# A change to a kernel

A Trainium2 kernel in Tile. Each change is traced through the code before it is run; then its result is given, and at the end why.

## The inputs

From the reference program:

~~~python
kernel_name = 'mk_adj_resnorm_d2_adj_128_c4e846'
def setup_inputs(seed: int = 0):
    np.random.seed(seed)
    _w = jnp.asarray
    def _rec_inputs():
        import jax
        import jax.numpy as jnp
        _gk = jax.random.key(seed)
        x = -0.0003929 + 0.9999 * jax.random.normal(jax.random.fold_in(_gk, 1), (16, 1024, 128), jnp.float32)
        _a = jax.random.bernoulli(jax.random.fold_in(_gk, 2), 0.015625, (1024, 1024))
        _a = jnp.logical_or(_a, jnp.swapaxes(_a, -1, -2))
        _a = jnp.logical_or(_a, jnp.eye(1024, dtype=bool))
        _af = _a.astype(jnp.float32)
        _af = _af * jax.random.uniform(jax.random.fold_in(_gk, 3), (1024, 1024), jnp.float32, 0.05, 0.00012207)
        adj = _af
        return x, adj
    x, adj = _rec_inputs()
    def _L0_gnn_setup():
        import jax, jax.numpy as jnp
        import numpy as np
        key = jax.random.key(seed)
        k1, k2, k3, k4 = jax.random.split(key, 4)
        B, N, F_in, F_out = (16, 8192, 128, 128)
        x = jax.random.normal(k1, (B, N, F_in), dtype=jnp.float32)
        adj = jax.random.uniform(k2, (N, N), dtype=jnp.float32) / N
        stdv = 1.0 / np.sqrt(F_in)
        weight = jax.random.uniform(k3, (F_in, F_out), dtype=jnp.float32, minval=-stdv, maxval=stdv)
        bias = jax.random.uniform(k4, (F_out,), dtype=jnp.float32, minval=-stdv, maxval=stdv)
        return {'x': x, 'adj': adj, 'weight': weight, 'bias': bias}
    _L0_gnn_all = _L0_gnn_setup()
    _L0_gnn_in = {k: v for k, v in _L0_gnn_all.items() if k in ('weight', 'bias', )}
    del _L0_gnn_all
    def _L1_gnn_setup():
        import jax, jax.numpy as jnp
        import numpy as np
        B, N, D = (32, 1024, 128)
        TIME_STEP = 5
        key = jax.random.key(seed)
        ks = jax.random.split(key, 12)
        s2 = 1.0 / np.sqrt(2 * D)
        s1 = 1.0 / np.sqrt(D)
        return {'input': jax.random.normal(ks[0], (B, N, D), jnp.float32), 'in_matrix': jax.random.uniform(ks[1], (N, N), jnp.float32), 'out_matrix': jax.random.uniform(ks[2], (N, N), jnp.float32), 'w3_w': jax.random.normal(ks[3], (D, 2 * D), jnp.float32) * s2, 'w3_b': jnp.zeros((D,), jnp.float32), 'u3_w': jax.random.normal(ks[4], (D, D), jnp.float32) * s1, 'u3_b': jnp.zeros((D,), jnp.float32), 'w4_w': jax.random.normal(ks[5], (D, 2 * D), jnp.float32) * s2, 'w4_b': jnp.zeros((D,), jnp.float32), 'w5_w': jax.random.normal(ks[6], (D, 2 * D), jnp.float32) * s2, 'w5_b': jnp.zeros((D,), jnp.float32), 'u5_w': jax.random.normal(ks[7], (D, D), jnp.float32) * s1, 'u5_b': jnp.zeros((D,), jnp.float32), 'time_step': TIME_STEP}
    _L1_gnn_all = _L1_gnn_setup()
    _L1_gnn_in = {k: v for k, v in _L1_gnn_all.items() if k in ('w3_w', 'w3_b', 'u3_w', 'u3_b', 'w4_w', 'w4_b', 'w5_w', 'w5_b', 'u5_w', 'u5_b', )}
    del _L1_gnn_all
    return {
        "x": x,
        "adj": adj,
        "L0_gnn_weight": _L0_gnn_in["weight"],
        "L0_gnn_bias": _L0_gnn_in["bias"],
        "L1_gnn_w3_w": _L1_gnn_in["w3_w"],
        "L1_gnn_w3_b": _L1_gnn_in["w3_b"],
        "L1_gnn_u3_w": _L1_gnn_in["u3_w"],
        "L1_gnn_u3_b": _L1_gnn_in["u3_b"],
        "L1_gnn_w4_w": _L1_gnn_in["w4_w"],
        "L1_gnn_w4_b": _L1_gnn_in["w4_b"],
        "L1_gnn_w5_w": _L1_gnn_in["w5_w"],
        "L1_gnn_w5_b": _L1_gnn_in["w5_b"],
        "L1_gnn_u5_w": _L1_gnn_in["u5_w"],
        "L1_gnn_u5_b": _L1_gnn_in["u5_b"],
    }
~~~

## The kernel

This version passes the check below. Parts that the changes do not touch are left out, as marked.

~~~python
from collections import deque
from contextlib import ExitStack, nullcontext
import concourse.bass as bass
import concourse.tile as tile
from concourse import mybir
from concourse.bass import ts
from concourse.masks import make_identity
from concourse._compat import with_exitstack
F32 = mybir.dt.float32
AF = mybir.ActivationFunctionType
ALU = mybir.AluOpType
EPS = 1e-5
STEPS = 5
QUAD = 4
@with_exitstack
def kernel_body(
    ctx: ExitStack,
    tc: tile.TileContext,
    x: bass.AP,
    adj: bass.AP,
    w0: bass.AP,
    b0: bass.AP,
# ... lines 23 to 33 left out
):
    nc = tc.nc
    B, N, D = x.shape
    P = 128
    C = N // P
    HALF = N // 2
    QT = N // 4
    SQ = 32
    CH = C // 2
    assert D == P and N == 1024 and B % QUAD == 0
    NQ = B // QUAD
    PSUM = bass.MemoryType.PSUM
    const = ctx.enter_context(tc.tile_pool(name="const", bufs=1))
    work = ctx.enter_context(tc.tile_pool(name="work", bufs=1))
    dram = ctx.enter_context(tc.tile_pool(name="dram", bufs=1, space=bass.MemoryType.DRAM))
    ps_m = ctx.enter_context(tc.tile_pool(name="ps_m", bufs=1, space=PSUM))
    rows = const.tile([P, QUAD, N], F32, name="rows")
    hid = const.tile([P, QUAD, N], F32, name="hid")
    agg = const.tile([P, QUAD, N], F32, name="agg")
    tsum = const.tile([P, 4, 2, HALF], F32, name="tsum")
    first = const.tile([P, 2, N], F32, name="first")
    hvs = const.tile([P, 2, HALF], F32, name="hvs")
    inner = [const.tile([P, 4, 2, QT], F32, name=f"inner{i}") for i in range(2)]
    ypad = [const.tile([P, N], F32, name=f"ypad{i}") for i in range(2)]
    z_of = [tsum[:, i].rearrange("p k x -> p (k x)") for i in (1, 0)]
    rh_of = [tsum[:, i].rearrange("p k x -> p (k x)") for i in (2, 3)]
    saved = dram.tile([B, P, N], F32, name="saved")
    turned = [dram.tile([16, P, 64], F32, name=f"turned{i}") for i in range(3)]
    closing = [dram.tile([16, P, 64], F32, name=f"closing{i}") for i in range(QUAD)]
    hidden = [dram.tile([16, P, 64], F32, name=f"hidden{i}") for i in range(QUAD)]
    seeded = [ps_m.tile([P, HALF], F32, name=f"seeded{i}") for i in range(2)]
    pb = ps_m.tile([P, HALF], F32, name="pb")
    turns = [0]
    def bank(name, i=None):
        if i is None:
            i = turns[0]
            turns[0] = (i + 1) % 3
        return ps_m.tile([P, HALF], F32, tag=f"g{i}", name=name)
    def as_rows(b, src):
        return src[b].rearrange("(p c) d -> p c d", c=C)
    def chunked(t):
        return t.rearrange("p (c d) -> p c d", c=C)
    def chunk_cols(t, c):
        return t.rearrange("p (n q c) -> p n c q", n=4, c=2)[:, c // 2, c % 2]
    def load(q, dst, src_of, ks=range(QUAD)):
        for k in ks:
            nc.sync.dma_start(dst[:, k], src_of(q * QUAD + k))
    def x_rows(b):
        return x[b].rearrange("(p c) d -> p (c d)", c=C)
    def saved_rows(b):
        return saved[b]
    queues = (nc.sync, nc.scalar)
# ... lines 86 to 94 left out
    power = const.tile([P, C], F32, name="power")
    nc.vector.memset(power, -0.5)
    warm = const.tile([P, 1], F32, name="warm")
    nc.scalar.copy(warm, power[:, :1])
    ident = const.tile([P, P], F32, name="ident")
    make_identity(nc, ident)
    blk = [const.tile([P, 2, CH, HALF], F32, name=f"a{i}") for i in range(2)]
    s1 = const.tile([P, CH, HALF], F32, name="s1")
    s2 = const.tile([P, CH, HALF], F32, name="s2")
    s4 = const.tile([P, CH, HALF], F32, name="s4")
    outer = {
        1: blk[0][:, 0], 2: blk[0][:, 1], 3: s4, 4: blk[1][:, 1], 5: s1, 6: s2, 7: blk[1][:, 0],
    }
    e12 = const.tile([P, 2, 4, 2, QT], F32, name="e12")
    extra = {n: const.tile([P, 3, 2, QT], F32, name=f"e{n}") for n in range(3, 8)}
    extra.update({1: e12[:, 0], 2: e12[:, 1]})
    def quarter(n, i, j):
        return outer[n][:, 2 * j : 2 * j + 2, ts(i, QT)]
    left = {}
    for n in outer:
        e = extra[n]
        left[n] = {
            1: quarter(n, 0, 0), 2: quarter(n, 0, 1), 3: e[:, 2], 4: quarter(n, 1, 1),
            5: e[:, 0], 6: e[:, 1], 7: e[:, 3] if n < 3 else quarter(n, 1, 0),
        }
    def left_sums(a11, a12, a21, a22, s1, s2, s3, s4, put=lambda op: op):
        put(nc.vector.tensor_add(s1, a21, a22))
        put(nc.vector.tensor_sub(s2, s1, a11))
        put(nc.vector.tensor_sub(s4, a12, s2))
        return put(nc.vector.tensor_sub(s3, a11, a21))
    def inner_left(n, *put):
        lt = left[n]
        left_sums(lt[1], lt[2], quarter(n, 1, 0), lt[4], lt[5], lt[6], lt[7], lt[3], *put)
    def inner_left_12():
        a = [[blk[0][:, :, 2 * j : 2 * j + 2, ts(i, QT)] for j in range(2)] for i in range(2)]
        return left_sums(*a[0], *a[1], e12[:, :, 0], e12[:, :, 1], e12[:, :, 3], e12[:, :, 2])
    def turn_adj(c):
        cols = raws[c].rearrange("p (q k) -> p k q", k=C)
        i, at = divmod(c, CH)
        for j in range(2):
            pt = bank(f"pt_adj_{c}_{j}")
            pt3 = pt.rearrange("p (k q) -> p k q", k=CH)
            for k in range(CH):
                op = nc.tensor.transpose(pt3[:, k, :], cols[:, j * CH + k, :], ident)
                if c < CH:
                    tc.keep_in_program_order(op)
            dst = blk[i][:, j, :, ts(at, P)]
            if j == 0 and i == 0:
                nc.vector.tensor_copy(dst, pt3)
            else:
                nc.scalar.copy(dst, pt3)
    for t in (pb, *seeded):
        for k in range(CH):
            nc.tensor.matmul(t[:, ts(k, P)], ident, ident, start=(k == 0), stop=True,
                             skip_group_check=True)
    for c in range(CH):
        turn_adj(c)
    last_left = inner_left_12()
    w0_sb = const.tile([P, D], F32, name="w0_sb")
    b0_bc = const.tile([P, D], F32, name="b0_bc")
    bias = const.tile([P, 8], F32, name="bias")
    bz = const.tile([P, 1], F32, name="bz")
    br = const.tile([P, 1], F32, name="br")
    bh = const.tile([P, 1], F32, name="bh")
    w_t = {n: const.tile([P, D], F32, name=f"{n}_t") for n in ("w3", "w4", "w5", "u3", "u5")}
    def layer0_weights():
        nc.sync.dma_start(w0_sb, w0)
        nc.sync.dma_start(b0_bc, bass.AP(tensor=b0.tensor, offset=b0.offset, ap=[[0, P], [1, D]]))
    raw_of = {
        "w3": (w3_w, hvs[:, 0, : 2 * D]), "w4": (w4_w, hvs[:, 0, 2 * D :]),
        "w5": (w5_w, hvs[:, 1, : 2 * D]), "u3": (u3_w, hvs[:, 1, 2 * D : 3 * D]),
        "u5": (u5_w, hvs[:, 1, 3 * D :]),
    }
    def load_layer1_weights():
        for j, v in enumerate((w3_b, w4_b, w5_b, u3_b, u5_b)):
            nc.sync.dma_start(bias[:, j : j + 1], v[:, None])
        for w, raw in raw_of.values():
            nc.sync.dma_start(raw, w)
    def layer1_weights():
        tc.keep_in_program_order(nc.vector.tensor_add(bz, bias[:, 0:1], bias[:, 3:4]))
        tc.keep_in_program_order(nc.vector.tensor_add(br, bias[:, 1:2], bias[:, 3:4]))
        tc.keep_in_program_order(nc.vector.tensor_add(bh, bias[:, 2:3], bias[:, 4:5]))
        for w, raw in raw_of.values():
            if w.shape[1] == 2 * D:
                tc.keep_in_program_order(
                    nc.vector.tensor_add(raw[:, :D], raw[:, :D], raw[:, D : 2 * D])
                )
    def turn_weights():
        for name, (_, raw) in raw_of.items():
            pt = bank(f"pt_{name}")
            tc.keep_in_program_order(nc.tensor.transpose(pt[:, :P], raw[:, :D], ident))
            nc.vector.tensor_copy(w_t[name], pt[:, :P])
    def layernorm(y, tag, store, now=False):
        n = y.shape[1]
        stats = work.tile([P, C, 6], F32, tag="stats", bufs=2, name=f"stats_{tag}")
        mv = work.tile([P, C, 2], F32, tag="mv", bufs=3, name=f"mv_{tag}")[:, :n]
        for c in range(n + 1):
            if c < n:
                pin(nc.vector.bn_stats(stats[:, c, :], y[:, c, :]))
            if c > 0:
                last_stats[0] = pin(nc.vector.bn_aggr(mv[:, c - 1, :], stats[:, c - 1, :]))
        rstd = work.tile([P, C], F32, tag="rstd", bufs=6, name=f"rstd_{tag}")[:, :n]
        shift = work.tile([P, C], F32, tag="shift", bufs=6, name=f"shift_{tag}")[:, :n]
        if now in (True, "DVE"):
            pin(nc.vector.tensor_scalar(rstd, mv[:, :, 1], EPS, None, ALU.add))
            pin(nc.vector.tensor_scalar(shift, mv[:, :, 0], -1.0, None, ALU.mult))
            nc.gpsimd.tensor_tensor(rstd, rstd, power[:, :n], ALU.pow)
            if now != "DVE":
                nc.gpsimd.tensor_tensor(shift, shift, rstd, ALU.mult)
        else:
            nc.gpsimd.tensor_scalar(rstd, mv[:, :, 1], EPS, None, ALU.add)
            nc.gpsimd.tensor_tensor(rstd, rstd, power[:, :n], ALU.pow)
            nc.gpsimd.tensor_tensor(shift, mv[:, :, 0], rstd, ALU.mult)
            nc.gpsimd.tensor_scalar(shift, shift, -1.0, None, ALU.mult)
        def apply(c):
            return nc.scalar.activation(
                y[:, c, :], y[:, c, :], AF.Identity,
                bias=shift[:, c : c + 1], scale=rstd[:, c : c + 1],
            )
        def put():
            nc.sync.dma_start(store, y)
        if now == "DVE":
            def step():
                for c in range(n):
                    pin(nc.vector.tensor_scalar(
                        y[:, c, :], y[:, c, :], shift[:, c : c + 1], rstd[:, c : c + 1],
                        ALU.add, ALU.mult,
                    ))
                put()
            return step
        elif now is True:
            for c in range(n):
                pin(apply(c))
            pin(nc.scalar.dma_start(store, y))
        else:
            for c in range(n):
                waiting.append((slot[0], lambda c=c: tc.keep_in_program_order(apply(c))))
            waiting.append((slot[0], put))
    last_stats, closed = [None], [None]
    waiting = deque()
    slot = [0]
    def drain(n, age=14, time=0):
        slot[0] += time
        while waiting and n > 0 and slot[0] - waiting[0][0] >= age:
            waiting.popleft()[1]()
            n -= 1
    def inner_sums(xs, dst):
        yield nc.vector.tensor_sub(dst[0], xs(0, 1), xs(0, 0))
        yield nc.vector.tensor_sub(dst[1], xs(1, 1), dst[0])
        yield nc.vector.tensor_sub(dst[2], xs(1, 1), xs(0, 1))
        yield nc.vector.tensor_sub(dst[3], xs(1, 0), dst[1])
    def blocks_of(src, ns):
        if ns in ((1, 2), (3,)):
            v = src.rearrange("p b (h j x) -> p b h j x", h=2, j=2)
            if ns == (1, 2):
                return lambda j, k: v[:, k, :, j]
            return lambda j, k: v[:, 2 + k, 1:2, j]
        at = {(6, 7): slice(1, 3), (5, 4): slice(0, 4, 3)}[ns]
        return lambda j, k: tsum[:, at, k, ts(j, QT)]
    def sums_of(src, ns, pinned=False):
        t = inner[0 if ns in ((1, 2), (6, 7)) else 1]
        for op in inner_sums(blocks_of(src, ns), [t[:, i, : len(ns)] for i in range(4)]):
            if pinned:
                tc.keep_in_program_order(op)
        return op
    def first_sums(src):
        return inner_sums(blocks_of(src, (1, 2)), [inner[0][:, i] for i in range(4)])
    def outer_sums(src, early=True, late=True, pinned=False):
        lo, hi = src[:, 0:2], src[:, 2:4]
        put = tc.keep_in_program_order if pinned else lambda op: op
        if early:
            put(nc.vector.tensor_sub(tsum[:, 2], hi[:, :, HALF:], hi[:, :, :HALF]))
            op = put(nc.vector.tensor_add(tsum[:, 1], tsum[:, 2], lo[:, :, :HALF]))
        if late:
            nc.vector.tensor_sub(tsum[:, 0], hi[:, :, :HALF], lo[:, :, :HALF])
            op = nc.vector.tensor_sub(tsum[:, 3], lo[:, :, HALF:], tsum[:, 1])
        return op
    def behind_closing():
        return tc.issue_after(closed[0].ins) if closed[0] else nullcontext()
    def chain(tag, src, turned, ns, results, hooks, order=(1, 5, 6, 2, 7, 3, 4)):
        xs = blocks_of(src, ns)
        t = inner[0 if ns in ((1, 2), (6, 7)) else 1]
        w = len(ns) * QT
        right = {
            1: xs(0, 0), 2: xs(1, 0), 3: xs(1, 1), 4: t[:, 3], 5: t[:, 0], 6: t[:, 1], 7: t[:, 2],
        }
        def chunk(a, o, c):
            form = "p (d c) -> p c d" if turned else "p (c d) -> p c d"
            return right[a][:, o].rearrange(form, c=2)[:, c]
        def flat(t):
            return t[:, :w].rearrange("p (o q) -> p o q", o=len(ns))
        pa = ps_m.tile([P, HALF], F32, tag="a", name=f"pa_{tag}")
        pc = ps_m.tile([P, HALF], F32, tag="c", name=f"pc_{tag}")
        fa, fb, fc = flat(pa), flat(pb), flat(pc)
        x11, x12, x21, x22 = results(0, 0), results(0, 1), results(1, 0), results(1, 1)
        after = {
            1: lambda: nc.scalar.copy(fb, fa),
            5: lambda: nc.scalar.copy(x22, fc),
            6: lambda: nc.scalar.copy(x12, fb),
            2: lambda: nc.scalar.copy(x11, fa),
            7: lambda: nc.vector.tensor_add(x22, fb, x22),
            3: lambda: nc.vector.tensor_add(x12, fc, x12),
            4: lambda: nc.scalar.copy(x21, fb),
        }
        bank_of = {1: pa, 2: pa, 5: pc, 3: pc, 6: pb, 7: pb, 4: pb}
        for item in order:
            for hook in hooks.get(item, ()):
                hook()
            a, part = item if isinstance(item, tuple) else (item, range(len(ns)))
            for o in part:
                n = ns[o]
                for c in range(2):
                    product = nc.tensor.matmul(
                        bank_of[a][:, ts(o, QT)], chunk(a, o, c), left[n][a][:, c, :],
                        start=(a in (1, 5) and o == 0 and c == 0), stop=(c == 1),
                        skip_group_check=True,
                    )
                    if turned and a in (5, 6, 2) and ns in ((1, 2), (3,)) and o == c == 0:
                        tc.keep_in_program_order(product)
                    if item != a or (ns == (5, 4) and a == 4):
                        tc.keep_in_program_order(product)
            if o < len(ns) - 1:
                continue
            with tc.high_priority(), behind_closing():
                after[a]()
            drain(2 if len(ns) == 2 else 1, time=len(ns))
        for hook in hooks.get("end", ()):
            hook()
    def aggregate(tag, src, hooks, turned=True):
        c12 = agg[:, 2:4, :HALF]
        def two(t):
            return t.rearrange("p (k n) -> p k n", k=2)
        def into(t):
            v = t.rearrange("p o (k i n) -> p o k i n", k=2, i=2)
            return lambda i, k: v[:, :, k, i]
        chain(f"12_{tag}", src, turned, (1, 2), into(first), hooks.get(12, {}))
        if turned:
            sums_of(src, (3,), True)
            outer = outer_sums(src, True, False, True)
        inner_67 = sums_of(src, (6, 7), turned)
        with tc.issue_after(inner_67.ins) if turned else nullcontext():
            if turned:
                outer_sums(src, False)
            nc.vector.tensor_add(agg[:, 0:2, :HALF], two(first[:, 0]), two(first[:, 1]))
        with tc.issue_after(outer.ins) if turned else nullcontext():
            chain(
                f"3_{tag}", src, turned, (3,), lambda i, k: agg[:, 2 + k : 3 + k, ts(i, QT)],
                hooks.get(3, {}),
            )
        sums_of(src, (5, 4))
        p6, p7, p5, p4 = (src[:, k] for k in range(4))
        chain(f"67_{tag}", src, turned, (6, 7), into(src[:, 0:2]), hooks.get(67, {}))
        nc.vector.tensor_add(p6, p6, first[:, 0])
        nc.vector.tensor_add(p7, p7, p6)
        nc.vector.tensor_add(c12, c12, two(p6))
        chain(
            f"54_{tag}", src, turned, (5, 4), into(src[:, 2:4]), hooks.get(54, {}),
            order=(1, 5, 6, 2, 7, (3, (0,)), 4, (3, (1,))),
        )
        for dst, a, b in ((0, p7, p4), (1, p7, p4), (2, p7, p5), (3, p7, p5)):
            cols = ts(dst % 2, HALF)
            nc.vector.tensor_add(agg[:, dst, HALF:], a[:, cols], b[:, cols])
            if dst >= 2:
                nc.vector.tensor_add(agg[:, dst, :HALF], agg[:, dst, :HALF], p5[:, cols])
    def seed_bias():
        for po in seeded:
            with tc.high_priority():
                tc.keep_in_program_order(nc.scalar.copy(
                    po.rearrange("p (k d) -> p k d", k=CH),
                    b0_bc[:, None, :].broadcast_to([P, CH, D]),
                ))
    def project(q, k, y):
        b = q * QUAD + k
        y = chunked(y)
        for h in range(2):
# ... lines 370 to 379 left out
    def pin(ins):
        return tc.keep_in_program_order(ins) if strict[0] else ins
    in_order = tc.keep_in_program_order
    UNITS = [(k, h if k < 3 else 1 - h) for k in range(QUAD) for h in range(2)]
    part_of = [0, 1, 2]
    next_sums = [None]
    pus = {}
    def gate_first(tag, u, part=None, seed=True):
        k, h = UNITS[u]
        pu = bank(f"pu_{tag}_{k}_{h}", part if part is None else part_of[part])
        in_order(nc.tensor.matmul(
            pu, w_t["u3"], hid[:, k, ts(h, HALF)], start=True, stop=True, skip_group_check=True
        ))
        pus[u] = pu
        if seed:
            gate_seed(u)
    def gate_seed(u):
        pin(nc.scalar.copy(seeded[u % 2], pus[u]))
    def gates_begin(tag, n):
        for u in range(n):
            gate_first(tag, u, u, u < 2)
    def gate_r(u, rest=True):
        k, h = UNITS[u]
        rh, cols, pu = rh_of[k % 2], ts(h, HALF), pus.pop(u)
        in_order(nc.tensor.matmul(
            pu, w_t["w4"], agg[:, k, cols], start=False, stop=True, skip_group_check=True
        ))
        pin(nc.scalar.activation(rh[:, cols], pu, AF.Sigmoid, bias=br))
        if rest:
            gate_rh(u)
    def gate_rh(u):
        k, h = UNITS[u]
        rh, cols = rh_of[k % 2], ts(h, HALF)
        pin(nc.vector.tensor_mul(rh[:, cols], rh[:, cols], hid[:, k, cols]))
    def gate_z(u):
        k, h = UNITS[u]
        cols, pz = ts(h, HALF), seeded[u % 2]
        in_order(nc.tensor.matmul(
            pz, w_t["w3"], agg[:, k, cols], start=False, stop=True, skip_group_check=True
        ))
        pin(nc.scalar.activation(z_of[k % 2][:, cols], pz, AF.Sigmoid, bias=bz))
    def update_products(tag, k, h, part=None):
        cols = ts(h, HALF)
        ph = bank(f"ph_{tag}_{k}_{h}", part if part is None else part_of[part])
        in_order(nc.tensor.matmul(ph, w_t["w5"], agg[:, k, cols], start=True, stop=False))
# ... lines 425 to 427 left out
        return ph
    def update_half(tag, k, h, part=None, urgent=False):
        cols = ts(h, HALF)
        ph = update_products(tag, k, h, part)
        hv = rh_of[k % 2][:, cols]
        pin(nc.scalar.activation(hv, ph, AF.Tanh, bias=bh))
        pinned = in_order if urgent else pin
        if urgent and h == 1:
            next_sums[0] = first_sums(rows)
            pinned(next(next_sums[0]))
        pinned(nc.vector.tensor_sub(hv, hv, hid[:, k, cols]))
        pinned(nc.vector.tensor_mul(hv, hv, z_of[k % 2][:, cols]))
        pinned(nc.vector.tensor_add(hid[:, k, cols], hid[:, k, cols], hv))
        if urgent:
            pinned(turn_rows(k, h))
            for _ in range(2 - h):
                pinned(next(next_sums[0]))
            if h == 1:
                fetch_rows(2)
    def half_of(h):
        return (slice(None), 4) if h is None else (ts(h, HALF), 2)
    def between(k, h):
        return turned[k % 2] if h is None else turned[2][ts(h, 8)]
    def turn_rows(k, h=None, to=None):
        cols, n = half_of(h)
        to = between(k, h) if to is None else to
        t = ypad[k % 2][:, cols]
        op = nc.vector.transpose(
            t.rearrange("p (to n j c) -> p n to c j", to=4, n=n, c=2),
            hid[:, k, cols].rearrange("p (n to i c) -> p n to c i", to=4, n=n, c=2),
        )
        tc.keep_in_program_order(nc.sync.dma_start(
            to.rearrange("g p x -> p g x"), t.rearrange("p (g x) -> p g x", x=64)
        ))
        return op
    def fetch_rows(k, h=None, come=None, dst=None):
        cols, n = half_of(h)
        come = between(k, h) if come is None else come
        dst = rows[:, k] if dst is None else dst
        src = come.rearrange("(to n) (s j) x -> to j (n s) x", n=n, s=4)
        for to in range(4):
            tc.keep_in_program_order(nc.sync.dma_start(
                dst[ts(to, SQ), cols].rearrange("j (m x) -> j m x", x=64), src[to]
            ))
    def turn_hidden(k, y, stage):
        v = y.rearrange("p (n c a j) -> p a n c j", n=4, c=2, a=4)
        w = 4 // len(stage)
        for f, t in enumerate(stage):
            if w == 4:
                nc.vector.transpose(t.rearrange("p (a n i c) -> p a n c i", a=4, n=4, c=2), v)
            else:
                for a in range(w):
                    nc.vector.transpose(
                        t[:, ts(a, QT)].rearrange("p (n i c) -> p n c i", n=4, c=2),
                        v[:, w * f + a],
                    )
            nc.sync.dma_start(
                hidden[k][ts(f, 4 * w)].rearrange("g p x -> p g x"),
                t.rearrange("p (g x) -> p g x", x=64),
            )
    def fetch_hidden(k):
        src = hidden[k].rearrange("(a n) (b j) x -> a j (n b) x", a=4, b=4)
        for a in range(4):
            nc.sync.dma_start(
                hid[ts(a, SQ), k].rearrange("j (m x) -> j m x", x=64), src[a]
            )
    def to_hidden(k):
        turn_hidden(k, rows[:, k], [agg[:, 2 * (k % 2) + f, HALF:] for f in range(2)])
        fetch_hidden(k)
    def turn(name, k, h):
        pt = bank(name)
        pt3 = pt.rearrange("p (k q) -> p k q", k=CH)
        for c in range(CH):
            pin(nc.tensor.transpose(pt3[:, c, :], chunk_cols(hid[:, k], h * CH + c), ident))
        return pt3
    def finish_half(q, k, h, y):
        cols = ts(h, CH)
        pt = turn(f"pt1_{q * QUAD + k}_{h}", k, h)
        with tc.high_priority():
            pin(nc.vector.tensor_add(y[:, cols, :], pt, y[:, cols, :]))
    def finish(q, k, y):
        for h in range(2):
            finish_half(q, k, h, chunked(y))
    def normalize(q, k, y, now=False):
        b = q * QUAD + k
        layernorm(chunked(y), f"1_{b}", as_rows(b, out), now)
    def normalize_part(q, k, cols, y, now):
        b = q * QUAD + k
        return layernorm(
            chunked(y)[:, cols], f"1_{b}_{cols.start}", as_rows(b, out)[:, cols], now
        )
    def call(f, *args):
        return lambda: f(*args)
    def projections(q):
# ... lines 522 to 525 left out
        hooks = {a: [call(project, q, k, ys[k])] for k, a in enumerate((5, 2, 3, "end"))}
        hooks.update({a: [seed_bias] for a in (1, 6, 7, 4)})
        return hooks
    def added_left():
        for at in (ts(0, CH // 2), ts(1, CH // 2)):
            nc.scalar.mul(outer[7][:, at], outer[7][:, at], -1.0)
            tc.keep_in_program_order(
                nc.gpsimd.dma_start(outer[7][:, at], outer[1][:, at], accum_op=ALU.add)
            )
# ... lines 535 to 540 left out
        put = tc.keep_in_program_order
# ... lines 542 to 544 left out
    def rest_sums():
        nc.vector.tensor_add(tsum[:, 1], tsum[:, 2], rows[:, 0:2, :HALF])
        nc.vector.tensor_sub(tsum[:, 3], rows[:, 0:2, HALF:], tsum[:, 1])
    rooms = [rows, hid]
    def turn_rest():
        for c in range(CH, C):
            turn_adj(c)
            if c % 2:
                outer_s1(c // 2 - 2)
    def outer_s1(at):
        cols = ts(at, QT)
        nc.vector.tensor_add(s1[:, :, cols], outer[7][:, :, cols], outer[4][:, :, cols])
    def outer_left():
        put = tc.keep_in_program_order
        nc.vector.tensor_sub(s2, s1, outer[1])
        put(nc.vector.tensor_sub(s4, outer[2], s2))
        inner_left(3)
    for q in range(NQ):
        room = rooms[q % 2]
        hooks = {}
        if q == 0:
# ... lines 566 to 569 left out
            }
            hooks[67] = {1: [call(inner_left, 5), call(inner_left, 4)]}
            layer0_weights()
            with tc.issue_after(last_left.ins):
                sums_of(rows, (1, 2))
        else:
            hooks[12] = projections(q - 1)
            hooks[12][6] += [call(sums_of, room, (3,)), call(outer_sums, room, False, True)]
        def fetch(q=q):
            drain(99, 0)
            if q == 0:
                for dst, b in [(hid[:, k], QUAD + k) for k in range(QUAD)] + [
                    (ypad[k], k) for k in range(2)
                ]:
                    tc.keep_in_program_order(nc.gpsimd.dma_start(dst, x_rows(b)))
                load_layer1_weights()
                return
            for k in range(2):
                nc.sync.dma_start(ypad[k], x_rows(q * QUAD + k))
            if q + 1 < NQ:
                load(q + 1, rooms[(q + 1) % 2], x_rows)
            else:
                load(0, rows, saved_rows)
        def ahead(room):
            sums_of(room, (1, 2))
            outer_sums(room, True, False)
        hooks.setdefault(67, {})["end"] = [fetch]
        hooks[54] = {7: [call(ahead, rooms[(q + 1) % 2])]}
        if q == 1:
            hooks[54][5] = [layer1_weights]
            hooks[54][4] = [turn_weights]
        if q == 0:
            with tc.issue_after(last_left.ins):
                aggregate(f"x{q}", room, hooks, False)
        else:
            aggregate(f"x{q}", room, hooks, False)
    spare = hvs.rearrange("p h x -> p (h x)")
    def close_load(q, k):
        fetch_rows(k, None, closing[k], ypad[0])
        tc.keep_in_program_order(nc.sync.dma_start(spare, saved_rows(q * QUAD + k)))
# ... lines 610 to 616 left out
    def next_load(q, k):
        tc.keep_in_program_order(nc.sync.dma_start(spare, saved_rows(q * QUAD + k)))
    def next_turn(k):
        turn_hidden(k, spare, [ypad[1]])
# ... lines 621 to 647 left out
        ph = {h: update_products(tag, k, h) for h in (1, 0)}
# ... lines 649 to 657 left out
        for cols in (slice(CH, C), slice(0, 2), slice(2, CH)):
# ... lines 659 to 672 left out
    for q in range(NQ):
        for s in range(STEPS):
# ... lines 675 to 690 left out
            else:
                hooks = {54: {}}
            last = s == STEPS - 1
            end = last and q == NQ - 1
            k = s if q else s - 1
            if q < NQ - 1 and 0 <= k < QUAD:
                hooks[3] = {1: [call(next_load, q + 1, k)]}
                hooks[67] = {1: [call(next_turn, k)]}
            if q > 0 and s > 0:
                hooks.setdefault(67, {})[5] = [call(close_load, q - 1, s - 1)]
                hooks[54] = {6: [call(close, q - 1, s - 1)]}
            if q == s == 0:
                hooks[54][3, (0,)] = [call(gates_begin, tag, 3)]
            hooks[54][4] = [call(gate_r, 0, False)]
            hooks[54][3, (1,)] = [call(gate_z, 0)]
            aggregate(tag, rows, hooks, s > 0)
            if end:
                load(q, rows, saved_rows)
            elif last:
                load(q + 1, rows, saved_rows)
            with behind_closing():
                gate_rh(0)
            if not end:
                gate_seed(2)
            gate_r(1)
            gate_z(1)
            if end:
                turns[0] = part_of[2]
                ending(q, tag)
                break
            def updated(k):
                if last:
                    turn_rows(k, None, closing[k])
                    fetch_hidden(k)
                elif k < 3:
                    turn_rows(k)
                    if k < 2:
                        fetch_rows(k)
            def step_update(u, part):
                k, h = UNITS[u]
                if last and u == 4:
                    sums_of(rows, (1, 2))
                    sums_of(rows, (3,))
                update_half(tag, k, h, part, not last and k == 3)
                if u % 2:
                    updated(k)
            for u in range(3, 8):
                gate_first(tag, u, (u - 3) % 3)
                step_update(u - 3, (u - 2) % 3)
                gate_r(u - 1)
                gate_z(u - 1)
            step_update(5, 2)
            gate_r(7)
            gate_z(7)
            step_update(6, 0)
            step_update(7, 1)
            part_of.insert(0, part_of.pop())
            then = f"{q}_{s + 1}" if not last else f"{q + 1}_0"
            gates_begin(then, 2 if q == NQ - 1 and s == STEPS - 2 else 3)
            if not last:
                fetch_rows(3, 1)
                fetch_rows(3, 0)
_INS = [
    "x", "adj", "L0_gnn_weight", "L0_gnn_bias",
    "L1_gnn_w3_w", "L1_gnn_w3_b", "L1_gnn_u3_w", "L1_gnn_u3_b", "L1_gnn_w4_w", "L1_gnn_w4_b",
    "L1_gnn_w5_w", "L1_gnn_w5_b", "L1_gnn_u5_w", "L1_gnn_u5_b",
]
_OUTS = [((16, 1024, 128), "float32")]
def kernel(**inputs):
# ... lines 760 to 766 left out
    for name in _INS:
        a = _np.ascontiguousarray(inputs[name])
        arrays[f"in_{name}_dram"] = a
        args.append(nc.dram_tensor(f"in_{name}_dram", a.shape, _mybir.dt.from_np(a.dtype), kind="ExternalInput").ap())
    for i, (shape, dtype) in enumerate(_OUTS):
        dt = _mybir.dt.from_np(_np.dtype(dtype))
        args.append(nc.dram_tensor(f"out_{i}_dram", shape, dt, kind="ExternalOutput").ap())
# ... lines 774 to 776 left out
    got = tuple(r.results[0][f"out_{i}_dram"] for i in range(len(_OUTS)))
    return got[0]
~~~

## The check

Each version is built for the chip and then run in the instruction-level simulator with its race detector on. The run must end, and the outputs must be finite and agree with the reference within bounds. A version can fail by a data race, a semaphore race, a deadlock, NaN or inf, wrong values, a read of memory that it has not written, or a refusal by the build. The simulator fills memory that was never written with NaN and refuses most reads of bytes that still belong to an earlier tile. Tile gives a tile its slot at its first write; tiles of one tag take their slots in the order in which the code first writes them, while other ready work may be reordered; a deadlock over slots is found when the kernel is built. The race detector takes semaphore waits and drains, with what follows from them, as order. Queue order serves between TensorE's matmuls and transposes, except in the row-tile case below; on another engine it does not order a compute instruction's write after an earlier compute instruction's read, whatever the distance. It also counts as data races, when nothing orders them, two engines on one PSUM bank and 32-partition quadrant, reads included; two matmuls from different row tiles of one tiling mode into one bank and quadrant; and two Pool instructions in which different Q7 cores both read or both write the same 16 partitions, the cores being counted from each operand's start partition. A wait on an engine's compute instruction covers its earlier compute instructions. Most reads of SBUF or PSUM bytes last written under another tensor's name are refused, padding included.

## Change 1, to the kernel above

~~~diff
--- before.py
+++ after.py
@@ -58,7 +58,7 @@
     z_of = [tsum[:, i].rearrange("p k x -> p (k x)") for i in (1, 0)]
     rh_of = [tsum[:, i].rearrange("p k x -> p (k x)") for i in (2, 3)]
     saved = dram.tile([B, P, N], F32, name="saved")
-    turned = [dram.tile([16, P, 64], F32, name=f"turned{i}") for i in range(3)]
+    turned = [dram.tile([16, P, 64], F32, name=f"turned{i}") for i in range(QUAD)]
     closing = [dram.tile([16, P, 64], F32, name=f"closing{i}") for i in range(QUAD)]
     hidden = [dram.tile([16, P, 64], F32, name=f"hidden{i}") for i in range(QUAD)]
     seeded = [ps_m.tile([P, HALF], F32, name=f"seeded{i}") for i in range(2)]
@@ -105,7 +105,8 @@
     outer = {
         1: blk[0][:, 0], 2: blk[0][:, 1], 3: s4, 4: blk[1][:, 1], 5: s1, 6: s2, 7: blk[1][:, 0],
     }
-    e12 = const.tile([P, 2, 4, 2, QT], F32, name="e12")
+    e12 = const.tile([P, 2, 3, 2, QT], F32, name="e12")
+    start3 = hvs.rearrange("p n (o q) -> p n o q", o=2)
     extra = {n: const.tile([P, 3, 2, QT], F32, name=f"e{n}") for n in range(3, 8)}
     extra.update({1: e12[:, 0], 2: e12[:, 1]})
     def quarter(n, i, j):
@@ -115,7 +116,7 @@
         e = extra[n]
         left[n] = {
             1: quarter(n, 0, 0), 2: quarter(n, 0, 1), 3: e[:, 2], 4: quarter(n, 1, 1),
-            5: e[:, 0], 6: e[:, 1], 7: e[:, 3] if n < 3 else quarter(n, 1, 0),
+            5: e[:, 0], 6: e[:, 1], 7: start3[:, n - 1] if n < 3 else quarter(n, 1, 0),
         }
     def left_sums(a11, a12, a21, a22, s1, s2, s3, s4, put=lambda op: op):
         put(nc.vector.tensor_add(s1, a21, a22))
@@ -127,7 +128,11 @@
         left_sums(lt[1], lt[2], quarter(n, 1, 0), lt[4], lt[5], lt[6], lt[7], lt[3], *put)
     def inner_left_12():
         a = [[blk[0][:, :, 2 * j : 2 * j + 2, ts(i, QT)] for j in range(2)] for i in range(2)]
-        return left_sums(*a[0], *a[1], e12[:, :, 0], e12[:, :, 1], e12[:, :, 3], e12[:, :, 2])
+        return left_sums(*a[0], *a[1], e12[:, :, 0], e12[:, :, 1], start3, e12[:, :, 2])
+    def settle_left_12():
+        for n in (1, 2):
+            nc.scalar.copy(quarter(n, 1, 0), left[n][7])
+            left[n][7] = quarter(n, 1, 0)
     def turn_adj(c):
         cols = raws[c].rearrange("p (q k) -> p k q", k=C)
         i, at = divmod(c, CH)
@@ -156,7 +161,10 @@
     bz = const.tile([P, 1], F32, name="bz")
     br = const.tile([P, 1], F32, name="br")
     bh = const.tile([P, 1], F32, name="bh")
-    w_t = {n: const.tile([P, D], F32, name=f"{n}_t") for n in ("w3", "w4", "w5", "u3", "u5")}
+    w_t = {n: const.tile([P, D], F32, name=f"{n}_t") for n in ("u3", "u5")}
+    split = const.tile([P, 10, D], F32, name="split")
+    SPLIT = {"w4": 0, "w3": 2, "w5": 4}
+    gate_left = {a: split[:, i] for a, i in {1: 0, 2: 1, 3: 9, 4: 3, 5: 6, 6: 7, 7: 8}.items()}
     def layer0_weights():
         nc.sync.dma_start(w0_sb, w0)
         nc.sync.dma_start(b0_bc, bass.AP(tensor=b0.tensor, offset=b0.offset, ap=[[0, P], [1, D]]))
@@ -182,8 +190,23 @@
     def turn_weights():
         for name, (_, raw) in raw_of.items():
             pt = bank(f"pt_{name}")
-            tc.keep_in_program_order(nc.tensor.transpose(pt[:, :P], raw[:, :D], ident))
-            nc.vector.tensor_copy(w_t[name], pt[:, :P])
+            if name in w_t:
+                tc.keep_in_program_order(nc.tensor.transpose(pt[:, :P], raw[:, :D], ident))
+                nc.vector.tensor_copy(w_t[name], pt[:, :P])
+                continue
+            for f in range(2):
+                twice = raw[:, None, ts(f, 64)].broadcast_to([P, 2, 64])
+                tc.keep_in_program_order(nc.tensor.transpose(pt[:, ts(f, P)], twice, ident))
+            i = SPLIT[name]
+            nc.vector.tensor_copy(
+                split[:, i : i + 2], pt[:, : 2 * P].rearrange("p (f d) -> p f d", f=2)
+            )
+        left_sums(*(split[:, i] for i in (0, 1, 2, 3, 6, 7, 8, 9)))
+    def whole_weights():
+        for to, (name, i) in enumerate(SPLIT.items(), 6):
+            for f in range(2):
+                nc.scalar.copy(split[ts(f, 64), to], split[ts(f, 64), i + f])
+            w_t[name] = split[:, to]
     def layernorm(y, tag, store, now=False):
         n = y.shape[1]
         stats = work.tile([P, C, 6], F32, tag="stats", bufs=2, name=f"stats_{tag}")
@@ -238,11 +261,11 @@
         while waiting and n > 0 and slot[0] - waiting[0][0] >= age:
             waiting.popleft()[1]()
             n -= 1
-    def inner_sums(xs, dst):
-        yield nc.vector.tensor_sub(dst[0], xs(0, 1), xs(0, 0))
-        yield nc.vector.tensor_sub(dst[1], xs(1, 1), dst[0])
-        yield nc.vector.tensor_sub(dst[2], xs(1, 1), xs(0, 1))
-        yield nc.vector.tensor_sub(dst[3], xs(1, 0), dst[1])
+    def inner_sums(xs, dst, engine=nc.vector):
+        yield engine.tensor_sub(dst[0], xs(0, 1), xs(0, 0))
+        yield engine.tensor_sub(dst[1], xs(1, 1), dst[0])
+        yield engine.tensor_sub(dst[2], xs(1, 1), xs(0, 1))
+        yield engine.tensor_sub(dst[3], xs(1, 0), dst[1])
     def blocks_of(src, ns):
         if ns in ((1, 2), (3,)):
             v = src.rearrange("p b (h j x) -> p b h j x", h=2, j=2)
@@ -320,7 +343,7 @@
             drain(2 if len(ns) == 2 else 1, time=len(ns))
         for hook in hooks.get("end", ()):
             hook()
-    def aggregate(tag, src, hooks, turned=True):
+    def aggregate(tag, src, hooks, turned=True, pairs=False):
         c12 = agg[:, 2:4, :HALF]
         def two(t):
             return t.rearrange("p (k n) -> p k n", k=2)
@@ -351,11 +374,18 @@
             f"54_{tag}", src, turned, (5, 4), into(src[:, 2:4]), hooks.get(54, {}),
             order=(1, 5, 6, 2, 7, (3, (0,)), 4, (3, (1,))),
         )
+        sums = gate_sums(0, nc.vector) if pairs else iter(())
         for dst, a, b in ((0, p7, p4), (1, p7, p4), (2, p7, p5), (3, p7, p5)):
             cols = ts(dst % 2, HALF)
             nc.vector.tensor_add(agg[:, dst, HALF:], a[:, cols], b[:, cols])
-            if dst >= 2:
+            if dst == 0:
+                next(sums, None)
+            elif dst == 1:
+                deque(sums, 0)
+            else:
                 nc.vector.tensor_add(agg[:, dst, :HALF], agg[:, dst, :HALF], p5[:, cols])
+        if pairs:
+            deque(gate_sums(1, nc.gpsimd), 0)
     def seed_bias():
         for po in seeded:
             with tc.high_priority():
@@ -444,21 +474,131 @@
                 pinned(next(next_sums[0]))
             if h == 1:
                 fetch_rows(2)
+    SIDES = ((0, 1), (1, 0))
+    z_to = (z_of, [agg[:, k] for k in range(2)])
+    r_to = (rh_of, [first[:, k] for k in range(2)])
+    gate_right = (
+        first.rearrange("p a (b x) -> p (a b) x", b=2),
+        inner[1].rearrange("p i o q -> p i (o q)"),
+    )
+    steps_of_h = inner[0].rearrange("p i o q -> p i (o q)")
+    BANKS = (
+        {"pa": ("g0", "g1"), "pc": ("s0", "s1"), "pb": ("b", "c"), "ph0": ("g2", "a"),
+         "ph1": ("g0", "g1")},
+        {"pa": ("s0", "s1"), "pc": ("b", "c"), "pb": ("g2", "a"), "ph0": ("g0", "g1"),
+         "ph1": ("s0", "s1")},
+    )
+    held = {}
+    standing = {"s0": seeded[0], "s1": seeded[1], "b": pb}
+    def take(tag, p, role):
+        held[p, role] = [
+            standing[i] if i in standing
+            else ps_m.tile([P, HALF], F32, tag=i, name=f"{role}_{tag}_{2 * p + e}")
+            for e, i in enumerate(BANKS[p][role])
+        ]
+        return held[p, role]
+    def side(p, j):
+        return ts(SIDES[p][j], HALF)
+    def gate_sums(p, engine):
+        return inner_sums(
+            lambda i, j: agg[:, 2 * p + i, side(p, j)],
+            [gate_right[p][:, i] for i in range(4)], engine,
+        )
+    def steps_along(p):
+        for e in range(2):
+            h = hid[:, 2 * p + e]
+            nc.gpsimd.tensor_sub(steps_of_h[:, 2 * p + e], h[:, side(p, 1)], h[:, side(p, 0)])
+    def seed_pair(tag, p, role):
+        for e, t in enumerate(take(tag, p, role)):
+            k = 2 * p + e
+            h = hid[:, k, side(p, 0)] if role == "pa" else steps_of_h[:, k]
+            in_order(nc.tensor.matmul(
+                t, w_t["u3"], h, start=True, stop=True, skip_group_check=True
+            ))
+    def times_h(p, e, cols):
+        r = r_to[p][e][:, cols]
+        nc.vector.tensor_mul(r, r, hid[:, 2 * p + e, cols])
+    def gate_product(tag, p, a):
+        n1, n2 = side(p, 0), side(p, 1)
+        right = {1: agg[:, 2 * p, n1], 2: agg[:, 2 * p + 1, n1], 3: agg[:, 2 * p + 1, n2]}
+        right.update({a: gate_right[p][:, i] for i, a in enumerate((5, 6, 7, 4))})
+        role = {1: "pa", 2: "pa", 5: "pc", 3: "pc"}.get(a, "pb")
+        for e in range(2):
+            at = ts(e, 64)
+            in_order(nc.tensor.matmul(
+                held[p, role][e], gate_left[a][at], right[a][at], start=False, stop=True,
+                skip_group_check=True,
+            ))
+        if a == 1:
+            take(tag, p, "pb")
+        for e in range(2):
+            pa, pb_, pc = (held[p, i][e] for i in ("pa", "pb", "pc"))
+            z, r = z_to[p][e], r_to[p][e]
+            if a == 1:
+                nc.scalar.copy(pb_, pa)
+            elif a == 5:
+                nc.scalar.copy(z[:, n2], pc)
+            elif a == 6:
+                nc.scalar.copy(r[:, n2], pb_)
+            elif a == 2:
+                nc.scalar.activation(r[:, n1], pa, AF.Sigmoid, bias=br)
+                times_h(p, e, n1)
+            elif a == 3:
+                nc.vector.tensor_add(r[:, n2], pc, r[:, n2])
+                nc.scalar.activation(r[:, n2], r[:, n2], AF.Sigmoid, bias=br)
+                times_h(p, e, n2)
+            elif a == 7:
+                nc.vector.tensor_add(z[:, n2], pb_, z[:, n2])
+                nc.scalar.activation(z[:, n2], z[:, n2], AF.Sigmoid, bias=bz)
+            else:
+                nc.scalar.activation(z[:, n1], pb_, AF.Sigmoid, bias=bz)
+    def carry(tag, p, j):
+        to = take(tag, p, f"ph{j}")
+        for f in range(2):
+            for e in range(2):
+                at = ts(e, 64)
+                in_order(nc.tensor.matmul(
+                    to[e], split[at, SPLIT["w5"] + f], agg[at, 2 * p + f, side(p, j)],
+                    start=(f == 0), stop=True, skip_group_check=True,
+                ))
+    def gates_of_pair(tag, p):
+        for a in (1, None, 2, 5, 6, 3, 7, None, 4):
+            if a is None:
+                carry(tag, p, int((p, "ph0") in held))
+            else:
+                gate_product(tag, p, a)
+    def reset_products(p, j):
+        for e in range(2):
+            in_order(nc.tensor.matmul(
+                held[p, f"ph{j}"][e], w_t["u5"], r_to[p][e][:, side(p, j)], start=False,
+                stop=True, skip_group_check=True,
+            ))
+    def update(p, j, e, put=lambda op: op):
+        cols, k = side(p, j), 2 * p + e
+        hv = rh_of[e][:, cols]
+        nc.scalar.activation(hv, held[p, f"ph{j}"][e], AF.Tanh, bias=bh)
+        nc.gpsimd.tensor_sub(hv, hv, hid[:, k, cols])
+        put(nc.vector.tensor_mul(hv, hv, z_to[p][e][:, cols]))
+        put(nc.vector.tensor_add(hid[:, k, cols], hid[:, k, cols], hv))
     def half_of(h):
         return (slice(None), 4) if h is None else (ts(h, HALF), 2)
     def between(k, h):
-        return turned[k % 2] if h is None else turned[2][ts(h, 8)]
-    def turn_rows(k, h=None, to=None):
+        return turned[k] if h is None else turned[k][ts(h, 8)]
+    def turn_rows(k, h=None, to=None, paired=False):
         cols, n = half_of(h)
-        to = between(k, h) if to is None else to
         t = ypad[k % 2][:, cols]
         op = nc.vector.transpose(
             t.rearrange("p (to n j c) -> p n to c j", to=4, n=n, c=2),
             hid[:, k, cols].rearrange("p (n to i c) -> p n to c i", to=4, n=n, c=2),
         )
-        tc.keep_in_program_order(nc.sync.dma_start(
-            to.rearrange("g p x -> p g x"), t.rearrange("p (g x) -> p g x", x=64)
-        ))
+        t = t.rearrange("p (g x) -> p g x", x=64)
+        if paired:
+            p, e = divmod(k, 2)
+            moves = [(between(2 * p + f, h)[:, ts(e, 64)], t[ts(f, 64)]) for f in range(2)]
+        else:
+            moves = [(between(k, h) if to is None else to, t)]
+        for to, t in moves:
+            tc.keep_in_program_order(nc.sync.dma_start(to.rearrange("g p x -> p g x"), t))
         return op
     def fetch_rows(k, h=None, come=None, dst=None):
         cols, n = half_of(h)
@@ -492,8 +632,26 @@
                 hid[ts(a, SQ), k].rearrange("j (m x) -> j m x", x=64), src[a]
             )
     def to_hidden(k):
-        turn_hidden(k, rows[:, k], [agg[:, 2 * (k % 2) + f, HALF:] for f in range(2)])
+        p, e = divmod(k, 2)
+        for f in range(2):
+            t = agg[:, 2 * (k % 2) + f, HALF:]
+            v = rows[:, 2 * p + f].rearrange("p (n c e a j) -> p e a n c j", n=4, c=2, e=2, a=2)
+            for a in range(2):
+                nc.vector.transpose(
+                    t[:, ts(a, QT)].rearrange("p (n i c) -> p n c i", n=4, c=2), v[:, e, a]
+                )
+            nc.sync.dma_start(
+                hidden[k][ts(f, 8)].rearrange("g p x -> p g x"),
+                t.rearrange("p (g x) -> p g x", x=64),
+            )
         fetch_hidden(k)
+    def load_pairs(q):
+        for p in range(2):
+            for f in range(2):
+                dst = rows[:, 2 * p + f].rearrange("p (c e x) -> p c e x", c=C, e=2)
+                for e in range(2):
+                    src = saved[q * QUAD + 2 * p + e].rearrange("p (c f x) -> p c f x", c=C, f=2)
+                    nc.sync.dma_start(dst[:, :, e], src[:, :, f])
     def turn(name, k, h):
         pt = bank(name)
         pt3 = pt.rearrange("p (k q) -> p k q", k=CH)
@@ -578,6 +736,7 @@
         def fetch(q=q):
             drain(99, 0)
             if q == 0:
+                settle_left_12()
                 for dst, b in [(hid[:, k], QUAD + k) for k in range(QUAD)] + [
                     (ypad[k], k) for k in range(2)
                 ]:
@@ -589,7 +748,7 @@
             if q + 1 < NQ:
                 load(q + 1, rooms[(q + 1) % 2], x_rows)
             else:
-                load(0, rows, saved_rows)
+                load_pairs(0)
         def ahead(room):
             sums_of(room, (1, 2))
             outer_sums(room, True, False)
@@ -699,57 +858,70 @@
             if q > 0 and s > 0:
                 hooks.setdefault(67, {})[5] = [call(close_load, q - 1, s - 1)]
                 hooks[54] = {6: [call(close, q - 1, s - 1)]}
-            if q == s == 0:
-                hooks[54][3, (0,)] = [call(gates_begin, tag, 3)]
-            hooks[54][4] = [call(gate_r, 0, False)]
-            hooks[54][3, (1,)] = [call(gate_z, 0)]
-            aggregate(tag, rows, hooks, s > 0)
             if end:
+                hooks[54][4] = [call(gate_r, 0, False)]
+                hooks[54][3, (1,)] = [call(gate_z, 0)]
+                aggregate(tag, rows, hooks)
                 load(q, rows, saved_rows)
-            elif last:
-                load(q + 1, rows, saved_rows)
-            with behind_closing():
-                gate_rh(0)
-            if not end:
-                gate_seed(2)
-            gate_r(1)
-            gate_z(1)
-            if end:
+                with behind_closing():
+                    gate_rh(0)
+                gate_r(1)
+                gate_z(1)
                 turns[0] = part_of[2]
                 ending(q, tag)
                 break
-            def updated(k):
+            hooks[54][5] = [call(steps_along, 0), call(steps_along, 1)]
+            hooks[54][3, (0,)] = [call(seed_pair, tag, 0, "pa")]
+            hooks[54][4] = [call(seed_pair, tag, 0, "pc")]
+            aggregate(tag, rows, hooks, s > 0, True)
+            if last:
+                load_pairs(q + 1)
+            final = q == NQ - 1 and s == STEPS - 2
+            gates_of_pair(tag, 0)
+            for j in range(2):
+                reset_products(0, j)
+                for e in range(2):
+                    update(0, j, e)
+            for k in range(2):
                 if last:
                     turn_rows(k, None, closing[k])
                     fetch_hidden(k)
-                elif k < 3:
-                    turn_rows(k)
-                    if k < 2:
-                        fetch_rows(k)
-            def step_update(u, part):
-                k, h = UNITS[u]
-                if last and u == 4:
-                    sums_of(rows, (1, 2))
-                    sums_of(rows, (3,))
-                update_half(tag, k, h, part, not last and k == 3)
-                if u % 2:
-                    updated(k)
-            for u in range(3, 8):
-                gate_first(tag, u, (u - 3) % 3)
-                step_update(u - 3, (u - 2) % 3)
-                gate_r(u - 1)
-                gate_z(u - 1)
-            step_update(5, 2)
-            gate_r(7)
-            gate_z(7)
-            step_update(6, 0)
-            step_update(7, 1)
-            part_of.insert(0, part_of.pop())
-            then = f"{q}_{s + 1}" if not last else f"{q + 1}_0"
-            gates_begin(then, 2 if q == NQ - 1 and s == STEPS - 2 else 3)
+                else:
+                    turn_rows(k, None, None, not final)
             if not last:
-                fetch_rows(3, 1)
-                fetch_rows(3, 0)
+                for k in range(2):
+                    fetch_rows(k)
+            seed_pair(tag, 1, "pa")
+            seed_pair(tag, 1, "pc")
+            gates_of_pair(tag, 1)
+            if final:
+                whole_weights()
+            if last:
+                sums_of(rows, (1, 2))
+                sums_of(rows, (3,))
+                for j in range(2):
+                    reset_products(1, j)
+                    for e in range(2):
+                        update(1, j, e)
+                for k in (2, 3):
+                    turn_rows(k, None, closing[k])
+                    fetch_hidden(k)
+            else:
+                sums = first_sums(rows)
+                for j in range(2):
+                    reset_products(1, j)
+                in_order(next(sums))
+                for j, h in enumerate(SIDES[1]):
+                    for e in range(2):
+                        update(1, j, e, in_order)
+                    in_order(next(sums))
+                    for k in (2, 3):
+                        in_order(turn_rows(k, h, None, not final))
+                    for k in (2, 3):
+                        fetch_rows(k, h)
+                in_order(next(sums))
+            if final:
+                gates_begin(f"{q}_{s + 1}", 2)
 _INS = [
     "x", "adj", "L0_gnn_weight", "L0_gnn_bias",
     "L1_gnn_w3_w", "L1_gnn_w3_b", "L1_gnn_u3_w", "L1_gnn_u3_b", "L1_gnn_w4_w", "L1_gnn_w4_b",
~~~

### Trace

**Step 1. The hunks in order.**
- `turned` grows from 3 to `QUAD` DRAM tiles.
- `e12` shrinks to three sums per block. `start3` is a view of `hvs` holding the fourth, and `left[1][7]`, `left[2][7]` point at it.
- `inner_left_12` writes `start3`. `settle_left_12` copies it into `quarter(n, 1, 0)` and repoints `left[n][7]`.
- `w_t` keeps only u3 and u5. `split` [P, 10, D] holds w4, w3, w5 halves in slots 0 to 5 and sums in 6 to 9. `turn_weights` fills it; `whole_weights` rebuilds whole matrices in 6 to 8.
- `inner_sums` takes an engine. `aggregate` takes `pairs` and calls `gate_sums`.
- New pair code: `BANKS`, `held`, `standing`, `take`, `seed_pair`, `gate_product`, `carry`, `gates_of_pair`, `reset_products`, `update`. PSUM tags g0, g1, g2, a, c and the standing tiles `seeded[0]`, `seeded[1]`, `pb`.
- `between`, `turn_rows`, `to_hidden`, `load_pairs` interleave the feature halves of two batches.
- `fetch` calls `settle_left_12` and `load_pairs(0)`. The step loop is rewritten.

**Step 2. `start3` and `hvs`.** `hvs` is [P, 2, 512], so `"p n (o q) -> p n o q", o=2` gives [P, 2, 2, 256]. The operand `a11` is `blk[0][:, :, 0:2, ts(0, QT)]`, the same shape. Does the layer-1 weight load overwrite it too early? `settle_left_12()` stands before `load_layer1_weights()` in `fetch`, so the scalar copies read `hvs` before the DMAs write it, and Tile adds that wait. The copies destroy `quarter(1, 1, 0)` and `quarter(2, 1, 0)`; `fetch` sits at `hooks[67]["end"]`, behind the products that need `outer[3]`, `outer[6]` and `outer[7]`. Some lines of those hooks are left out, but chain 67 itself consumes `left[6]` and `left[7]`.

**Step 3. Space.** `e12` falls from 16384 to 12288 bytes a partition, three `w_t` tiles drop 1536, and `split` adds 5120: a net fall of 512 bytes. No PSUM tag is new: g0, g1, g2, a, c plus three standing tiles make eight banks.

**Step 4. Split weights.** `twice` repeats 64 columns, so after the transpose partition 64r+x of `split[:, i + f]` holds W[d, 64f+x]. `whole_weights` copies partitions `ts(f, 64)` of slot i+f to the same partitions of slots 6, 7, 8, giving whole transposes. It is called after `gates_of_pair(tag, 1)` at `final`, when the sums in 6 to 8 have no later reader.

**Step 5. Row tiles.** `gate_product` runs K=64 on partitions 0 to 63 for e=0 and 64 to 127 for e=1. Could two row tiles meet in one bank? Entry e=0 of every `BANKS` pair is among g0, s0, b, g2; entry e=1 is among g1, s1, c, a. The sets are disjoint, so row tiles keep to separate banks.

**Step 6. `has_written` behind scalar copies.** At a=1 `nc.scalar.copy(pb_, pa)` seeds `pb` and c, and the products then use `start=False`. The Trainium skill's PSUM page says a scalar write leaves the bits alone, so they must already be set. For c, chain 54 covers columns 0 to 511 after its one `start`. For `pb`, the identity matmuls, and later the `pc` seeds of pair 1, set all columns. For g2 and a in pair 1, pair 0's `carry` with `start=(f == 0)` wrote all 512 columns. The bits are set everywhere.

**Step 7. First trip of `gates_of_pair`, q=0, s=0, p=0.** The order is 1, None, 2, 5, 6, 3, 7, None, 4. `pa` is in g0, g1 and `pc` in s0, s1. After a=1, `carry(tag, p, int((p, "ph0") in held))` finds no key, so j=0, and `take` puts ph0 in g2, a. Chain 54's `pa` on tag a ended at its product 2, so the slot is free. Product 2 finishes `pa` and its sigmoid reads it. At the second None the key (0, "ph0") exists, j=1, and ph1 takes g0, g1 after the last access of `pa`. This trip is sound.

For p=1 the key (1, "ph0") is absent as well, so ph0 takes g0, g1 after pair 0's updates were written in the code, and ph1 takes s0, s1, whose `pa` accesses ended at a=2.

**Step 8. Second trip, q=0, s=1, p=0.** Is `held` emptied between steps? Its accesses are `held = {}` outside the loop, the assignment and return in `take`, and plain reads in `gate_product`, `gates_of_pair`, `reset_products` and `update`. None pops or clears it, and the lines left out belong to code that predates this name.

So (0, "ph0") is still present from s=0. After a=1 the first None evaluates `int(True)` and calls `carry(tag, 0, 1)`, not j=0. That takes role ph1, `("g0", "g1")`, and `take` makes new tiles on those tags.

**Step 9. What g0 and g1 hold then.** `seed_pair(tag, 0, "pa")` put this step's `pa` in g0, g1 at hook `(3, (0,))`. Product 1 accumulated into it. Product 2 comes after the carry in code and still writes `held[p, "pa"]`, followed by `nc.scalar.activation(r[:, n1], pa, ...)`.

The pool has `bufs=1`, so the new g0 tile gets its slot only when the old one is released, and release depends on every accessor, product 2 and its sigmoid included. Yet the carry matmul and product 2 are both wrapped in `in_order`, which is `tc.keep_in_program_order`, on TensorE. Carry must issue before product 2; carry also needs the slot that only product 2 and the sigmoid free. Nothing reorders out of this cycle.

**Step 10. Remaining places, briefly.** The second None at s=1 would repeat j=1 and leave ph0 pointing at last step's tiles, so `reset_products(0, 0)` would use stale tiles. In the `turn_rows` paired moves, `[16, P, 64]` sliced by `ts(e, 64)` and rearranged to `p g x` against `t[ts(f, 64)]` gives [64, 16, 64] on both sides. GpSimd operands in `steps_along`, `gate_sums(1, ...)` and `update` are SBUF only, so its lack of PSUM access is respected. The three-dimensional `twice` as a transpose operand covers 128 columns; the Trainium skill does not say whether the builder minds the extra dimension.

**Step 11. Weighing.** The slot cycle at the second step is fixed by program order and met on every schedule when the kernel is built. The forecast is a deadlock over the slots of g0 and g1, with a small remainder for an earlier builder refusal.

Verdict before the run: it deadlocks (chance of passing: 4 in 100).

### Result

The version was refused by the build.

~~~text
AssertionError: matmul: the stationary operand (lhsT) lowers to [[1024, 128], [0, 2], [1, 64]], which must be a [K, M] pattern with exactly one free dimension (got 3 dims including the partition dim); slice or rearrange lhsT so its free dims merge (the compiler back end: "RHS AP can only have one free dimension")
  line 764, in kernel_body: aggregate(f"x{q}", room, hooks, False)
  line 373, in aggregate: chain(
  line 325, in chain: hook()
  line 199, in turn_weights: tc.keep_in_program_order(nc.tensor.transpose(pt[:, ts(f, P)], twice, ident))
~~~

## Trying a fix

The message refuses the stationary operand of the `transpose` in `turn_weights`: `[[1024, 128], [0, 2], [1, 64]]` is 128 partitions with the row step of `hvs`, then the repeat and 64 columns of `twice`. A step of 0 cannot merge with a step of 1, so two free dimensions remain where one is allowed. The line `twice = ...broadcast_to([P, 2, 64])` set it off. This repair supplies 128 real adjacent columns. `layer1_weights` has already added `raw[:, D : 2 * D]` into `raw[:, :D]`, so those columns are free: the second half goes there twice, then the first half over columns 64 to 127. The refusal also hid steps 8 and 9: `held` keeps `(0, "ph0")`, so the second trip carries j=1 first. Each call must count its own carries.

~~~diff
--- before.py
+++ after.py
@@ -195,7 +195,13 @@
                 nc.vector.tensor_copy(w_t[name], pt[:, :P])
                 continue
+            nc.vector.tensor_copy(
+                raw[:, D : 2 * D].rearrange("p (r x) -> p r x", r=2),
+                raw[:, None, 64:D].broadcast_to([P, 2, 64]),
+            )
+            nc.vector.tensor_copy(raw[:, 64:D], raw[:, :64])
             for f in range(2):
-                twice = raw[:, None, ts(f, 64)].broadcast_to([P, 2, 64])
-                tc.keep_in_program_order(nc.tensor.transpose(pt[:, ts(f, P)], twice, ident))
+                tc.keep_in_program_order(
+                    nc.tensor.transpose(pt[:, ts(f, P)], raw[:, ts(f, P)], ident)
+                )
             i = SPLIT[name]
             nc.vector.tensor_copy(
@@ -563,7 +569,8 @@
                 ))
     def gates_of_pair(tag, p):
+        halves = iter(range(2))
         for a in (1, None, 2, 5, 6, 3, 7, None, 4):
             if a is None:
-                carry(tag, p, int((p, "ph0") in held))
+                carry(tag, p, next(halves))
             else:
                 gate_product(tag, p, a)
~~~

Each transpose now reads 128 adjacent columns, one free dimension, with the same values, and no space is added. Every pair carries j=0 and then j=1, so g0 and g1 are retaken only after the sigmoid of `pa`. What remains is code the build had not reached: `hooks[54][5]` may replace a left-out hook, and K=64 products follow K=128 seeds in one bank, which the race detector may judge. A pass is somewhat likelier than not. Chance of passing: 70 in 100.

The patched version passed the check.

The run confirms the patched version as a whole, not on a chip. The added vector copies and the real columns cure the refusal, and both carries of each pair keep their place. The patch gives up nothing of the change, only two small copies for each of three weights. The carry hunk was not tested alone, so the deadlock of step 9 stays unproven. The forecast's doubt about `hooks[54][5]` guessed at left-out lines; the check found nothing there.

## Why change 1 failed

The message itself gives the rule that decides: lhsT must be a [K, M] pattern with exactly one free dimension. The outer free dimension of `twice` would merge with the inner one only if its step were 64; a broadcast makes it 0. Before the change the operand was `raw[:, :D]`, one run of 128 columns, and the line kept that form for u3 and u5.

On a chip. The build refuses this version, so no program exists and nothing reaches a chip.

The trace in hindsight. Step 4 worked out the values that `twice` gives but did not ask whether the operand was legal. Step 10 came to the place and left it open, and step 11 kept it only as "a small remainder". The strides were computable from the printed line. The unchanged `cols[:, j * CH + k, :]` and `chunk_cols(hid[:, k], h * CH + c)` each have a single strided free dimension, so they gave no cover for a broadcast.

Even with the cycle of steps 8 and 9 taken as certain, this place is met first: `turn_weights` is hooked at `q == 1` of the layer-0 loop, before any code of the step loop runs.

Step 7's claim that the slot of tag a is free holds. The forecast of step 11, a deadlock over the slots of g0 and g1, did not come about: the build refused the version before that code was reached. The patched version mends that place too, so no run shows the cycle.

To carry over. When a change feeds a broadcast or strided view to a matmul or transpose as the stationary operand, write out its [step, count] pairs and check that the free dimensions merge into one, before ranking any later fault.
